# A change to a kernel

A Trainium2 kernel in Tile. Each change is traced through the code before it is run; then its result is given, and at the end why.

## The inputs

From the reference program:

~~~python
kernel_name = 'mk_recurrent_d1_jaxref_r8_95ae8a'
_drawn_inputs = setup_inputs
def setup_inputs(seed: int=0):
    np.random.seed(seed)
    _w = jnp.asarray
    def _L0_attn_setup():
        import jax, jax.numpy as jnp
        import numpy as np
        D_MODEL, N_HEADS, LATENT, ROPE = (512, 128, 64, 64)
        HEAD_DIM = D_MODEL // N_HEADS
        B, S = (2, 128)
        key = jax.random.key(seed)
        ks = jax.random.split(key, 9)
        def w(k, i, o):
            return jax.random.normal(k, (i, o), dtype=jnp.float32) * (1.0 / np.sqrt(i))
        return {'x': jax.random.normal(ks[0], (B, S, D_MODEL), dtype=jnp.float32), 'Wq_down': w(ks[1], D_MODEL, LATENT), 'Wq_up': w(ks[2], LATENT, N_HEADS * HEAD_DIM), 'Wq_rope': w(ks[3], D_MODEL, N_HEADS * ROPE), 'Wkv_down': w(ks[4], D_MODEL, LATENT), 'Wk_up': w(ks[5], LATENT, N_HEADS * HEAD_DIM), 'Wv_up': w(ks[6], LATENT, N_HEADS * HEAD_DIM), 'Wk_rope': w(ks[7], D_MODEL, ROPE), 'Wo': w(ks[8], N_HEADS * HEAD_DIM, D_MODEL)}
    _L0_attn_in = _L0_attn_setup()
    def _L0_ffn_setup():
        import jax, jax.numpy as jnp
        import numpy as np
        LORA_SCALING = 1.0 / 2.0
        def _qlora_linear(x, wq, A, B):
            w = jnp.tile(wq, (1, 4))
            base = x @ w.T
            lora = x @ A.T @ B.T
            return base + lora * LORA_SCALING
        key = jax.random.key(seed)
        ks = jax.random.split(key, 10)
        d, h, r = (512, 1376, 2)
        return {'x': jax.random.normal(ks[0], (16, 1, d), dtype=jnp.float32), 'w1q': jax.random.normal(ks[1], (h, d // 4), dtype=jnp.float32) * 0.02, 'a1': jax.random.normal(ks[2], (r, d), dtype=jnp.float32) * 0.02, 'b1': jax.random.normal(ks[3], (h, r), dtype=jnp.float32) * 0.02, 'w3q': jax.random.normal(ks[4], (h, d // 4), dtype=jnp.float32) * 0.02, 'a3': jax.random.normal(ks[5], (r, d), dtype=jnp.float32) * 0.02, 'b3': jax.random.normal(ks[6], (h, r), dtype=jnp.float32) * 0.02, 'w2q': jax.random.normal(ks[7], (d, h // 4), dtype=jnp.float32) * 0.02, 'a2': jax.random.normal(ks[8], (r, h), dtype=jnp.float32) * 0.02, 'b2': jax.random.normal(ks[9], (d, r), dtype=jnp.float32) * 0.02}
    _L0_ffn_in = _L0_ffn_setup()
    _d = {'L0_attn_x': _L0_attn_in['x'], 'L0_attn_Wq_down': _L0_attn_in['Wq_down'], 'L0_attn_Wq_up': _L0_attn_in['Wq_up'], 'L0_attn_Wq_rope': _L0_attn_in['Wq_rope'], 'L0_attn_Wkv_down': _L0_attn_in['Wkv_down'], 'L0_attn_Wk_up': _L0_attn_in['Wk_up'], 'L0_attn_Wv_up': _L0_attn_in['Wv_up'], 'L0_attn_Wk_rope': _L0_attn_in['Wk_rope'], 'L0_attn_Wo': _L0_attn_in['Wo'], 'L0_ffn_w1q': _L0_ffn_in['w1q'], 'L0_ffn_a1': _L0_ffn_in['a1'], 'L0_ffn_b1': _L0_ffn_in['b1'], 'L0_ffn_w3q': _L0_ffn_in['w3q'], 'L0_ffn_a3': _L0_ffn_in['a3'], 'L0_ffn_b3': _L0_ffn_in['b3'], 'L0_ffn_w2q': _L0_ffn_in['w2q'], 'L0_ffn_a2': _L0_ffn_in['a2'], 'L0_ffn_b2': _L0_ffn_in['b2']}
    _x0 = _d['L0_attn_x']
    _d['L0_attn_x'] = jax.random.normal(jax.random.fold_in(jax.random.key(seed), 1), (8, 256, 512), dtype=_x0.dtype)
    del _x0
    return _d
def setup_inputs(seed=0):
    import zlib
    import numpy as np
    out = dict(_drawn_inputs(seed))
    spreads = {}
    factors = {}
    for name, (base, spread) in spreads.items():
        noise = np.random.default_rng([zlib.crc32(name.encode()), seed]).standard_normal(out[name].shape)
        drawn = base * np.exp(spread * noise) if base else spread * noise
        out[name] = jnp.asarray(drawn.astype(out[name].dtype))
    for name, factor in factors.items():
        out[name] = (out[name] * factor).astype(out[name].dtype)
    return out
~~~

## The kernel

This version passes the check below. Parts that the changes do not touch are left out, as marked.

~~~python
from contextlib import ExitStack
import concourse.bass as bass
import concourse.tile as tile
from concourse import mybir
from concourse.bass import ds
from concourse.masks import make_identity
from concourse._compat import with_exitstack
F32 = mybir.dt.float32
I32 = mybir.dt.int32
AF = mybir.ActivationFunctionType
ALU = mybir.AluOpType
AX = mybir.AxisListType
PSUM = bass.MemoryType.PSUM
P = 128
B, S, D = 8, 256, 512
NT = B * S
KT = D // P
H, HD, R, LAT = 128, 4, 64, 64
NG, NI = 8, 8
TB = 512
NTB = NT // TB
F = 1376
FQ = F // 4
CH = [(0, 128), (128, 128), (256, 88)]
NCH = 11
EPS = 1e-5
QSCALE = float((HD + R) ** -0.5)
@with_exitstack
def mla_ffn_gate_kernel(
# ... lines 30 to 38 left out
    kmask: bass.AP,
    w1t: bass.AP,
    w3t: bass.AP,
    a13: bass.AP,
    b13: bass.AP,
    w2t: bass.AP,
    a2: bass.AP,
    b2: bass.AP,
    out: bass.AP,
):
    nc = tc.nc
    ctx.enter_context(tc.manual_schedule())
    def pool(name, bufs, stack=ctx, **kw):
        return stack.enter_context(tc.tile_pool(name=name, bufs=bufs, **kw))
    const = pool("const", 1)
    ident = const.tile([P, P], F32, name="ident")
    make_identity(nc, ident)
    wup_sb = const.tile([P, 4, P], F32, name="wup_sb")
    wv_sb = const.tile([P, 4, P], F32, name="wv_sb")
    mask_sb = const.tile([P, 8], F32, name="mask_sb")
    sides_sb = const.tile([P, 2], F32, name="sides_sb")
    vpads = [const.tile([P, 8, 4, 32], F32, name=f"vpad{n}") for n in range(2)]
    dram = pool("dram", 1, space=bass.MemoryType.DRAM)
    xs_d = [dram.tile([P, 7, 2, S], F32, name=f"xs_d{n}") for n in range(NTB)]
    cs_d = [dram.tile([P, TB], F32, name=f"cs_d{n}") for n in range(NTB)]
    krs_d = [dram.tile([R, TB], F32, name=f"kr_d{n}") for n in range(NTB)]
    sums_d = [dram.tile([P, 4, 2, P], F32, name=f"sums_d{n}") for n in range(32)]
    gates_d = [dram.tile([P, D], F32, name=f"gate_d{n}") for n in range(NT // P)]
    actp = pool("act", 4)
    wp = pool("wrope", 2)
    qcp = pool("qc", 2)
    qrp = pool("qr", 4)
    vp = pool("v", 2)
    wsp = pool("wsum", 2)
    xsp = pool("xsum", 1)
    qtp = pool("qt", 1)
    ps_all = pool("ps", 8, space=PSUM)
    def bank(name):
        return ps_all.tile([P, 512], F32, tag="b", name=name)
# ... lines 78 to 81 left out
    def load_act(b):
        if b < B:
            acts[b] = actp.tile([P, 3, S], F32, tag="act", name=f"act_{b}")
            cols = ds(b % 2 * S, S)
            nc.sync.dma_start(out=acts[b][:, 0, :], in_=cs_d[b // 2][:, cols])
            kr = krs_d[b // 2].rearrange("(a i) s -> i a s", a=2)[:, :, cols]
            for r in range(4):
                nc.sync.dma_start(out=acts[b][32 * r : 32 * r + 32, 1:3, :], in_=kr)
    def load_rope(j):
        if j < units:
            t = wp.tile([P, KT, 4 * R], F32, tag="w", name=f"w_{j}")
            sg, u = j // 4 % 8, j % 4
            nc.sync.dma_start(out=t, in_=w_rope[sg, u // 2][:, :, ds(u % 2 * 4 * R, 4 * R)])
            ropes[j] = t
    def sum_w(j):
        if j < units:
            t = wsp.tile([P, 4, 2, P], F32, tag="ws", name=f"ws_{j}")
            if j < 32:
# ... lines 100 to 103 left out
                nc.gpsimd.tensor_sub(t[:, 3], q(0, 1), t[:, 1])
                nc.sync.dma_start(out=sums_d[j], in_=t)
            else:
                nc.sync.dma_start(out=t, in_=sums_d[j % 32])
            wsums[j] = t
    def sum_x(p, xnT):
        q = lambda k, e: xnT[:, 2 * k : 2 * k + 2, ds(e * S, S)]
        for i, of in ((0, q(0, 0)), (1, q(1, 0)), (2, q(1, 1))):
            nc.sync.dma_start(out=xs_d[p][:, i], in_=of)
        t = {i: xsp.tile([P, 2, S], F32, tag=f"x{i}", name=f"xt{i}_{p}") for i in range(3, 7)}
        for i, one, two in (
            (3, q(0, 1), q(0, 0)),
            (4, q(1, 1), t[3]),
            (5, q(1, 1), q(0, 1)),
            (6, q(1, 0), t[4]),
        ):
            nc.gpsimd.tensor_sub(t[i], one, two)
            nc.sync.dma_start(out=xs_d[p][:, i], in_=t[i])
    def load_xs(p):
        if p < B // 2:
            xsums[p] = {}
            for i in (0, 4, 5, 3, 1, 6, 2):
                xsums[p][i] = xsp.tile([P, 2, S], F32, tag=f"x{i}", name=f"x{i}_{p}")
                nc.sync.dma_start(out=xsums[p][i], in_=xs_d[p][:, i])
    def on_columns(to, w, x, start, stop):
        for t in range(4):
            tile_ = slice(32 * t, 32 * t + 32)
            nc.tensor.matmul(to[tile_], w[:, tile_], x, start=start, stop=stop, skip_group_check=True)
    def product(bank_, w, x, first):
        for c in range(2):
            on_columns(bank_, w[:, c], x[:, c], first and c == 0, c == 1)
    class Project:
        def __init__(self, j):
            self.j = j
            self.n, self.u = 2 * (j // 4), j % 4
            w, self.s = ropes[j], wsums[j]
            self.a = lambda a, k: w[:, 2 * k : 2 * k + 2, a::2]
            self.x = xsums[j // 32]
            if self.u == 0:
                for n in (self.n, self.n + 1):
                    qrs[n] = qrp.tile([P, 2, 8, 4, 32], F32, tag="qr", name=f"qr_{n}")
            self.banks = []
            self.e = [qtp.tile([P, S], F32, tag=f"e{i}", name=f"e{i}_{j}") for i in range(4)]
        def out(self, a, e):
            return qrs[self.n + e][:, a, :, self.u, :]
        def split(self, t):
            return t.rearrange("p (q i) -> p q i", i=32)
        def first(self):
            for i, (w, x) in enumerate(
                ((self.a(0, 0), 0), (self.s[:, 1], 4), (self.s[:, 2], 5), (self.s[:, 0], 3))
            ):
                self.banks.append(bank(f"q{i}_{self.j}")[:, 0:S])
                product(self.banks[i], w, self.x[x], True)
        def take(self, i):
            nc.scalar.copy(self.e[i], self.banks[i])
        def join(self):
            m1, m6, m7, m5 = self.e
            nc.gpsimd.tensor_add(m6, m6, m1)
            nc.gpsimd.tensor_add(m7, m7, m6)
            nc.gpsimd.tensor_add(self.out(1, 1), self.split(m7), self.split(m5))
        def second(self):
            for i, w, x in ((0, self.a(0, 1), 1), (2, self.a(1, 1), 6), (3, self.s[:, 3], 2)):
                product(self.banks[i], w, self.x[x], False)
            nc.scalar.copy(self.out(0, 0), self.split(self.banks[0]))
        def end(self):
            nc.vector.tensor_add(self.out(1, 0), self.split(self.e[1]), self.split(self.banks[2]))
            nc.vector.tensor_add(self.out(0, 1), self.split(self.e[1]), self.split(self.banks[3]))
        def all(self):
            self.first()
            for i in (0, 2, 3, 1):
                self.take(i)
            self.join()
            self.second()
            self.end()
    class Prepare:
        def __init__(self, p, g):
            self.p, self.g = p, g
            self.qk = [bank(f"q{'qk'[k]}_{p}_{g}") for k in range(2)]
            for t in range(4):
                to = slice(32 * t, 32 * t + 32)
                for e in range(2):
                    for k in range(2):
                        rows = slice(64 * k, 64 * k + 64)
                        nc.tensor.matmul(
                            self.qk[k][to, ds(e * S, S)],
                            wup_sb[rows, g, to],
                            acts[2 * p + e][rows, 0, :],
                            start=True,
                            stop=True,
                        )
        def take(self):
            qc = qcp.tile([P, 2, S], F32, tag="qc", name=f"qc_{self.p}_{self.g}")
            nc.scalar.copy(qc.rearrange("p e s -> p (e s)"), self.qk[0])
            kc = qcp.tile([P, 2, S], F32, tag="kc", name=f"kc_{self.p}_{self.g}")
            nc.scalar.mul(kc.rearrange("p e s -> p (e s)"), self.qk[1], QSCALE)
            for e in range(2):
                qks[2 * self.p + e, self.g] = qc[:, e], kc[:, e]
    def spread(n):
        b, sg = blocks[n]
        qcm = qcp.tile([P, 8, 4, 32], F32, tag="qcm", name=f"qcm_{n}")
        nc.gpsimd.tensor_mul(
            qcm,
            qks[b, sg // 2][0].rearrange("p (q i) -> p q i", i=32).unsqueeze(2).to_broadcast([P, 8, 4, 32]),
            mask_sb[:, ds(4 * (sg % 2), 4)].unsqueeze(1).unsqueeze(3).to_broadcast([P, 8, 4, 32]),
        )
        qcms[n] = qcm
    def values(b):
        vall = vp.tile([P, 8, 8, 4, HD], F32, tag="vall", name=f"vall_{b}")
        flat = vall.rearrange("p k s r d -> p (k s r d)")
        for half in range(2):
            ps = bank(f"vps_{b}_{half}")
            for k in range(4):
                for t in range(4):
                    nc.tensor.matmul(
                        ps[32 * t : 32 * t + 32, ds(k * P, P)],
                        acts[b][:, 0, ds((4 * half + k) * 32, 32)],
                        wv_sb[:, t, :],
                        start=True,
                        stop=True,
                    )
            nc.scalar.copy(flat[:, ds(half * 512, 512)], ps)
        valls[b] = vall
    def place_values(n):
        b, sg = blocks[n]
        vpad = vpads[sg % 2]
        for t in range(4):
            rows = slice(32 * t, 32 * t + 32)
            nc.gpsimd.tensor_copy(vpad[rows, :, :, 8 * t + 4 * (sg % 2) :][..., :4], valls[b][rows, :, sg])
        vpad_of[n] = vpad
    def first_phase(between):
        st = ExitStack()
        fw = pool("fw", 1, st)
        wdn_sb = fw.tile([P, KT, P], F32, name="wdn_sb")
        ck_sb = fw.tile([P, KT, P], F32, name="ck_sb")
        cks_sb = fw.tile([P, 1], F32, name="cks_sb")
        w1_sb = fw.tile([P, NCH, P], F32, name="w1_sb")
        w3_sb = fw.tile([P, NCH, P], F32, name="w3_sb")
        b13_sb = fw.tile([98, NCH, P], F32, name="b13_sb")
        w2_sb = fw.tile([P, 3, D], F32, name="w2_sb")
        a2_sb = fw.tile([P, 4, 3, 32], F32, name="a2_sb")
        f1 = pool("f1", 1, st)
        f2 = pool("f2", 2, st)
        xts, xns, xnT, xsum, mids = {}, {}, {}, {}, {}
        def load_x(tb):
            xts[tb] = []
            for n in range(4):
                t = f1.tile([P, D], F32, tag="xt", name=f"xt_{tb}_{n}", bufs=6)
                nc.sync.dma_start(out=t, in_=x[ds(tb * TB + n * P, P), :])
                xts[tb].append(t)
        def load_chunks(to, of):
            of = of.rearrange("p (q f) -> p q f", q=4)
            nc.sync.dma_start(
                out=to[:, 0:8].rearrange("p (q n) m -> p q (n m)", q=4), in_=of[:, :, 0:256]
            )
            nc.sync.dma_start(out=to[:, 8:11, 0:88], in_=of[:, 0:3, 256:344])
            nc.sync.dma_start(
                out=to[:, 8:10, 96:128],
                in_=of[:, 3, 256:320].rearrange("p (m i) -> p m i", m=2),
            )
            nc.sync.dma_start(out=to[:, 10, 96:120], in_=of[:, 3, 320:344])
        for t in (w1_sb, w3_sb, b13_sb):
            nc.gpsimd.memset(t[:, 8:11, 88:96], 0.0)
            nc.gpsimd.memset(t[:, 10, 120:128], 0.0)
        load_x(0)
        with tc.tile_pool(name="ckr", bufs=1) as ckr:
            kr_raw = ckr.tile([P, KT, R], F32, name="kr_raw")
            a_raw = ckr.tile([P, KT, 34], F32, name="a_raw")
            nc.sync.dma_start(out=kr_raw, in_=w_kr.rearrange("(c p) m -> p c m", p=P)[:, :, 0:R])
            nc.sync.dma_start(out=a_raw, in_=a13.rearrange("(c p) m -> p c m", p=P))
            nc.gpsimd.memset(ck_sb, 0.0)
            nc.gpsimd.memset(cks_sb, QSCALE)
            kr_eo = kr_raw.rearrange("p c (h i a) -> p c h i a", h=2, a=2)
            for j in range(4):
                nc.gpsimd.memset(cks_sb[32 * j : 32 * j + 2], 0.5)
                nc.gpsimd.tensor_copy(
                    ck_sb[:, :, ds(32 * j, 2)], a_raw[:, :, ds(32 * (j % 2), 2)]
                )
                nc.gpsimd.tensor_copy(
                    ck_sb[:, :, ds(32 * j + 2, 16)], kr_eo[:, :, j % 2, :, j // 2]
                )
        nc.sync.dma_start(out=wdn_sb, in_=w_down.rearrange("(c p) m -> p c m", p=P))
        for n in range(2):
            for k in range(2):
                load_chunks(
                    b13_sb[64 * n + 32 * k : 64 * n + 32 * k + 2], b13[32 * k : 32 * k + 2, :]
                )
        load_chunks(w1_sb, w1t)
        load_chunks(w3_sb, w3t)
        load_x(1)
        def norm(tb):
            mv = f2.tile([P, 4, 2], F32, tag="mv", name=f"mv_{tb}")
            for n in range(4):
                s6 = f2.tile([P, 6], F32, tag="st", name=f"st_{tb}_{n}")
                nc.vector.bn_stats(s6, xts[tb][n])
                nc.vector.bn_aggr(mv[:, n, :], s6)
            ve = f2.tile([P, 4], F32, tag="ve", name=f"ve_{tb}")
            nc.vector.tensor_scalar_add(ve, mv[:, :, 1], EPS)
            i0 = f2.tile([P, 4], I32, tag="i0", name=f"i0_{tb}")
            nc.vector.tensor_single_scalar(i0, ve.bitcast(I32), 1, ALU.logical_shift_right)
            r0 = f2.tile([P, 4], I32, tag="r0", name=f"r0_{tb}")
            nc.vector.tensor_scalar(r0, i0, -1.0, float(0x5F3759DF), ALU.mult, ALU.add)
            r = r0.bitcast(F32)
            e = f2.tile([P, 4], F32, tag="e", name=f"e_{tb}")
            for step in range(3):
                new = f2.tile([P, 4], F32, tag=f"r{step}", name=f"r_{tb}_{step}")
                if tb == 0:
                    nc.vector.scalar_tensor_tensor(e, r, -0.5, r, ALU.mult, ALU.mult)
                    nc.vector.scalar_tensor_tensor(e, e, 1.0, ve, ALU.mult, ALU.mult)
                    nc.vector.scalar_tensor_tensor(new, e, 1.5, r, ALU.add, ALU.mult)
                else:
                    nc.gpsimd.tensor_mul(e, r, r)
                    nc.gpsimd.tensor_mul(e, e, ve)
                    nc.gpsimd.tensor_scalar(e, e, -0.5, 1.5, ALU.mult, ALU.add)
                    nc.gpsimd.tensor_mul(new, e, r)
                r = new
            off = f2.tile([P, 4], F32, tag="off", name=f"off_{tb}")
            if tb:
                nc.gpsimd.tensor_mul(off, mv[:, :, 0], r)
                nc.gpsimd.tensor_scalar(off, off, -1.0, None, ALU.mult)
            return mv, r, off
        def norm_rest(tb, mv, rstd, off):
            xns[tb] = xts[tb]
            for n, xn in enumerate(xts[tb]):
                one = rstd[:, n : n + 1]
                if tb:
                    nc.scalar.activation(xn, xn, AF.Identity, bias=off[:, n : n + 1], scale=one)
                else:
                    nc.vector.tensor_scalar(xn, xn, mv[:, n, 0:1], one, ALU.subtract, ALU.mult)
        def turn(tb):
            a = f1.tile([P, KT, TB], F32, tag="act1", name=f"act1_{tb}")
            xnT[tb] = a
            for n in range(4):
                pt = bank(f"xpt_{tb}_{n}")
                for c in range(KT):
                    nc.tensor.transpose(pt[:, ds(c * P, P)], xns[tb][n][:, ds(c * P, P)], ident)
                pt = pt.rearrange("p (c s) -> p c s", c=KT)
                if n % 2 == 0:
                    nc.scalar.copy(a[:, 0:KT, ds(n * P, P)], pt)
                else:
                    nc.vector.tensor_copy(a[:, 0:KT, ds(n * P, P)], pt)
            xs = f2.tile([P, TB], F32, tag="xs", name=f"xs_{tb}")
            xs2 = f1.tile([P, TB], F32, tag="tmp", name=f"xs2_{tb}")
            nc.vector.tensor_add(xs, a[:, 0, :], a[:, 1, :])
            nc.gpsimd.tensor_add(xs2, a[:, 2, :], a[:, 3, :])
            nc.vector.tensor_add(xs, xs, xs2)
            xsum[tb] = xs
        def over_xn(tb, name, weights):
            ps = bank(f"{name}_{tb}")
            for cols in (ds(0, S), ds(S, S)) if name == "pm" and tb == 0 else (ds(0, TB),):
                for c in range(KT):
                    on_columns(
                        ps[:, cols], weights[:, c, :], xnT[tb][:, c, cols], c == 0, c == KT - 1
                    )
            return ps
        def narrow(tb):
            mid = f2.tile([P, TB], F32, tag="mid", name=f"mid_{tb}")
            nc.vector.tensor_scalar_mul(mid, over_xn(tb, "pm", ck_sb), cks_sb[:, 0:1])
            mids[tb] = mid
            for j in range(4):
                nc.sync.dma_start(
                    out=krs_d[tb][ds(16 * j, 16), :], in_=mid[32 * j + 2 : 32 * j + 18, :]
                )
        def down(tb):
            c = f1.tile([P, TB], F32, tag="tmp", name=f"c_{tb}")
            nc.scalar.copy(c, over_xn(tb, "pp", wdn_sb))
            nc.sync.dma_start(out=cs_d[tb], in_=c)
            sum_x(tb, xnT[tb])
        sets, hTs, h4s, mid2ps = {}, {}, {}, {}
        def pair(u):
            return [2 * (i % 4) + i // 4 if i < 8 else i for i in range(2 * u, min(2 * u + 2, NCH))]
        def low(tb, u):
            sets[tb, u] = []
            for i, c in enumerate(pair(u)):
                for k in range(2):
                    ps = bank(f"p{'xy'[k]}_{tb}_{u}_{i}")
                    r = slice(64 * i + 32 * k, 64 * i + 32 * k + 2)
                    nc.tensor.matmul(
                        ps, b13_sb[r, c], mids[tb][r], start=True, stop=False, skip_group_check=True
                    )
                    sets[tb, u].append(ps)
        def main(tb, u):
            n = u // 2
            if u % 2 == 0:
                hTs[tb, n] = f2.tile([P, 4, TB], F32, tag="hT", name=f"hT_{tb}_{n}")
            h = hTs[tb, n]
            for i, c in enumerate(pair(u)):
                px, py = sets[tb, u][2 * i : 2 * i + 2]
                on_columns(px, w1_sb[:, c], xsum[tb], False, True)
                on_columns(py, w3_sb[:, c], xsum[tb], False, True)
                gate = f2.tile([P, TB], F32, tag="gate", name=f"gate_{tb}_{u}_{i}")
                nc.scalar.activation(gate, px, AF.Silu)
                if c < 8:
                    nc.vector.tensor_mul(h[:, c // 2, :], gate, py)
                else:
                    m = c - 8
                    nc.vector.tensor_mul(h[0:96, m, :], gate[0:96], py[0:96])
                    nc.vector.tensor_mul(
                        h[32 * m : 32 * m + 32, 3, :], gate[96:128], py[96:128]
                    )
        def fold(tb, n):
            rows = CH[n][1]
            h = hTs[tb, n]
            if n == 0:
                h4s[tb] = f1.tile([P, 3, TB], F32, tag="h4", name=f"h4_{tb}")
            if n == 2:
                nc.gpsimd.memset(h4s[tb][64:96, n, :], 0.0)
            h4 = h4s[tb][:rows, n, :]
            h4b = f1.tile([P, TB], F32, tag="h4b", name=f"h4b_{tb}_{n}")
            nc.gpsimd.tensor_add(h4, h[:rows, 0, :], h[:rows, 1, :])
            nc.gpsimd.tensor_add(h4b[:rows], h[:rows, 2, :], h[:rows, 3, :])
            nc.gpsimd.tensor_add(h4, h4, h4b[:rows])
        def low_out(tb, n):
            rows = CH[n][1]
            h = hTs.pop((tb, n))
            if n == 0:
                mid2ps[tb] = bank(f"pm2_{tb}")
            for q in range(4):
                nc.tensor.matmul(
                    mid2ps[tb][32 * q : 32 * q + 32, :],
                    a2_sb[:rows, q, n, :],
                    h[:rows, q, :],
                    start=(n == 0),
                    stop=(n == 2),
                )
            if n == 2:
                m2 = mid2ps.pop(tb)
                to = h4s[tb][96:128, n, :]
                nc.scalar.mul(to, m2[0:32], 0.5)
                for q in range(1, 4):
                    nc.vector.scalar_tensor_tensor(
                        to, m2[32 * q : 32 * q + 32], 0.5, to, ALU.mult, ALU.add
                    )
        def gate_out(tb):
            pfs = [bank(f"pf_{tb}_{n}") for n in range(4)]
            for ks in ((0, 1), (2,)):
                for n in range(4):
                    for k in ks:
                        on_columns(
                            pfs[n], h4s[tb][:, k, ds(n * P, P)], w2_sb[:, k, :], k == 0, k == 2
                        )
            for n in range(4):
                gs = f2.tile([P, D], F32, tag="gs", name=f"gs_{tb}_{n}")
                nc.scalar.activation(gs, pfs[n], AF.Silu)
                nc.sync.dma_start(out=gates_d[4 * tb + n], in_=gs)
        idle = bank("idle")
        for n in range(48):
            nc.tensor.transpose(idle[:, ds(n % 4 * P, P)], ident, ident)
        norm_rest(0, *norm(0))
        turn(0)
        narrow(0)
        between(0)
        for to, of in ((a2_sb, a2), (w2_sb, w2t), (w2_sb[96:98, 2, :], b2[0:2, :])):
            nc.sync.dma_start(out=to, in_=of)
        down(0)
        for tb in range(NTB):
            more = tb + 1 < NTB
            for u in range(6):
                low(tb, u)
                main(tb, u)
                if u in (2, 4):
                    fold(tb, u // 2 - 1)
                    low_out(tb, u // 2 - 1)
                if u == 1 and more:
                    stats = norm(tb + 1)
                if u == 4 and more:
                    norm_rest(tb + 1, *stats)
                if u == 1 and tb + 2 < NTB:
                    load_x(tb + 2)
                if tb == NTB - 2 and u == 1:
                    between(1)
                if u == 5:
                    fold(tb, 2)
                if not more:
                    between(u + 2)
            if more:
                turn(tb + 1)
                low_out(tb, 2)
                narrow(tb + 1)
                down(tb + 1)
            else:
                low_out(tb, 2)
            gate_out(tb)
        nc.scalar.activation(cks_sb, cks_sb, AF.Exp)
        between(8)
        st.close()
    def set_up():
        raw = qrp.tile([P, 2, 8, 4, 32], F32, tag="qr", name="raw")
        raw = raw.rearrange("p a q u i -> p (a q u i)")
        up_raw, v_raw = raw[:, 0 : 8 * P], raw[:, 8 * P : 8 * P + H * HD]
        nc.sync.dma_start(out=up_raw, in_=w_up.rearrange("l g m -> l (g m)"))
        nc.sync.dma_start(out=v_raw[64:128, :], in_=w_v)
        for t in range(4):
            nc.sync.dma_start(out=mask_sb[32 * t : 32 * t + 32, :], in_=kmask[0:32, :])
        nc.gpsimd.memset(wv_sb[0:64], 0.0)
        up = up_raw.rearrange(
            "l (g h u z j i d) -> l g h u z j i d", g=4, h=2, u=2, z=2, i=2, d=HD
        )
        vr = v_raw.rearrange("l (s u j i d) -> l s u j i d", s=8, u=2, i=2, d=HD)
        for r in range(4):
            for h in range(2):
                to = slice(32 * r + 16 * h, 32 * r + 16 * h + 16)
                of = up[:, :, h, r % 2, 0, :, r // 2, :]
                nc.gpsimd.tensor_copy(wup_sb[:, :, to].rearrange("l g (j d) -> l g j d", d=HD), of)
            for t in range(4):
                nc.gpsimd.tensor_copy(
                    wv_sb[64:128, t, :].rearrange("l (s r d) -> l s r d", s=8, d=HD)[:, :, r],
                    vr[64:128, :, r % 2, t, r // 2, :],
                )
        nc.vector.tensor_reduce(
            sides_sb, mask_sb.rearrange("p (n e) -> p e n", e=2), AX.X, ALU.add
        )
        for n, v in enumerate(vpads):
            nc.gpsimd.memset(v, 0.0)
            for t in range(4):
                nc.gpsimd.memset(v[32 * t : 32 * t + 32, :, :, 8 * t + 4 - 4 * n :][..., :4], 1.0)
    def between(step):
        if step == 0:
            set_up()
        elif step == 1:
            load_act(0)
            load_act(1)
            for j in range(2):
                load_rope(j)
        elif step == 2:
            load_xs(0)
            for j in range(2):
                sum_w(j)
            Prepare(0, 0).take()
            spread(0)
        elif step == 3:
            values(0)
            values(1)
            place_values(0)
        elif step < 8:
            Project(step - 4).all()
            load_rope(step - 2)
            if step < 6:
                sum_w(step - 2)
        else:
            sum_w(4)
            sum_w(5)
            load_act(2)
            load_act(3)
# ... lines 547 to 551 left out
    wo_sb = w2p.tile([P, KT, D], F32, name="wo_sb")
    wo = w_o.rearrange("(c e u t i d) m -> e u t i d c m", e=2, u=2, t=4, i=2, d=HD)
    for r in range(4):
        for t in range(4):
            for e in range(2):
                p = 32 * r + 8 * t + 4 * e
                nc.sync.dma_start(out=wo_sb[p : p + 4], in_=wo[e, r % 2, t, r // 2])
    tp = pool("pt", 3)
    scs, nmxs, prs, pts, accs, outT = {}, {}, {}, {}, {}, {}
    def score(n, f):
        b, sg = blocks[n]
        qcm, qr, kc, a = qcms[n], qrs[n], qks[b, sg // 2][1], acts[b]
        sc = [bank(f"sc_{n}_{f}_{r}").rearrange("p (h k) -> p h k", h=2) for r in range(4)]
        for part in range(3):
            for h in range(2):
                q = 2 * f + h
                for r in range(4):
                    rows = slice(32 * r, 32 * r + 32)
                    if part == 0:
                        lhs, rhs = qcm[rows, q], kc[rows, :]
                    else:
                        lhs, rhs = qr[rows, part - 1, q], a[rows, part, :]
                    nc.tensor.matmul(
                        sc[r][:, h, :],
                        lhs.rearrange("p t i -> p (t i)"),
                        rhs,
                        start=(part == 0 and h == 0),
                        stop=(part == 2),
                        skip_group_check=True,
                    )
        scs[n, f] = sc
    def maxima(n, f):
        nmx = smp.tile([P, 4, 2], F32, tag="nmx", name=f"nmx_{n}_{f}")
        for r in range(4):
            nc.vector.tensor_reduce(nmx[:, r, :], scs[n, f][r], AX.X, ALU.max, negate=True)
        nmxs[n, f] = nmx
    def exponentials(n, f, r):
        p = prp.tile([P, 2, S], F32, tag="pr", name=f"pr_{n}_{f}_{r}")
        for h in range(2):
            nc.scalar.activation(
                p[:, h, :], scs[n, f][r][:, h, :], AF.Exp, bias=nmxs[n, f][:, r, h : h + 1]
            )
        prs[n, f, r] = p
    def transpose(n, f, r):
        if f % 2 == 0:
            pts[n, f // 2, r] = tp.tile([P, 8, 4, 32], F32, tag=f"pt{r}", name=f"pt_{n}_{f}_{r}")
        nc.vector.transpose(
            pts[n, f // 2, r].rearrange("p k q i -> p q k i")[:, ds(2 * (f % 2), 2)],
            prs.pop((n, f, r)).rearrange("p h (k j) -> p h k j", j=32),
        )
# ... lines 602 to 618 left out
    def gather(n, cols=ds(0, S)):
        b, sg = blocks[n]
        if n not in accs:
            accs[n] = [
                smp.tile([P, S], F32, tag=f"acc{what}{sg % 2}{b % 2}", name=f"acc{what}_{n}", bufs=1)
# ... lines 624 to 634 left out
    def normalize(n, cols=ds(0, S)):
        b, sg = blocks[n]
        x, y = accs[n - 2]
        if sg == 1 and b not in outT:
            outT[b] = op.tile([P, 4, S], F32, tag="outT", name=f"outT_{b}", bufs=3)
        if n not in recs:
            recs[n] = smp.tile([P, S], F32, tag="rec", name=f"rec_{n}", bufs=1)
# ... lines 642 to 649 left out
    def load_out(b, n, spare=False):
        g, xr = (
            prp.tile([P, D], F32, tag="pr", name=f"{what}_{b}_{n}")
            if spare
            else op.tile([P, D], F32, tag=what, name=f"{what}_{b}_{n}", bufs=1)
            for what in ("g", "xr")
        )
        nc.sync.dma_start(out=g, in_=gates_d[2 * b + n])
        nc.sync.dma_start(out=xr, in_=x[ds(b * S + n * P, P), :])
        gxs[b, n] = g, xr
    pos = {}
    def put(b, n, chunks):
        if (b, n) not in pos:
            pos[b, n] = bank(f"po_{b}_{n}")
        for c in chunks:
            on_columns(
                pos[b, n], outT[b][:, c, ds(n * P, P)], wo_sb[:, c, :], c == 0, c == KT - 1
            )
    def give(b, n, engine=nc.gpsimd, parts=1):
        g, xr = gxs.pop((b, n))
        for i in range(parts):
            cols = ds(i * (D // parts), D // parts)
            nc.vector.tensor_mul(g[:, cols], pos[b, n][:, cols], g[:, cols])
            engine.tensor_add(g[:, cols], g[:, cols], xr[:, cols])
            nc.sync.dma_start(out=out[ds(b * S + n * P, P), cols], in_=g[:, cols])
    def finish(b, n):
        put(b, n, range(KT))
        give(b, n)
# ... lines 678 to 775 left out
    def upper(w):
        o = np.zeros((LAT, NG, 2, 64), f)
        o[..., :32] = w.reshape(LAT, NG, 2, 32)
        return o.reshape(LAT, NG, P)
# ... lines 780 to 786 left out
    b13 = np.zeros((34, F), f)
# ... lines 788 to 811 left out
def kernel(**inputs):
# ... lines 813 to 818 left out
    for name, a in _layouts(inputs).items():
        a = _np.ascontiguousarray(a)
        arrays[f"in_{name}_dram"] = a
        args.append(nc.dram_tensor(f"in_{name}_dram", a.shape, F32, kind="ExternalInput").ap())
    args.append(nc.dram_tensor("out_0_dram", (NT, D), F32, kind="ExternalOutput").ap())
# ... lines 824 to 828 left out
~~~

## The check

Each version is built for the chip and then run in the instruction-level simulator with its race detector on. The run must end, and the outputs must be finite and agree with the reference within bounds. A version can fail by a data race, a semaphore race, a deadlock, NaN or inf, wrong values, a read of memory that it has not written, or a refusal by the build. The simulator fills memory that was never written with NaN and refuses most reads of bytes that still belong to an earlier tile. Tile gives a tile its slot at its first write; tiles of one tag take their slots in the order in which the code first writes them, while other ready work may be reordered; a deadlock over slots is found when the kernel is built. The race detector takes semaphore waits and drains, with what follows from them, as order. Queue order serves between TensorE's matmuls and transposes, except in the row-tile case below; on another engine it does not order a compute instruction's write after an earlier compute instruction's read, whatever the distance. It also counts as data races, when nothing orders them, two engines on one PSUM bank and 32-partition quadrant, reads included; two matmuls from different row tiles of one tiling mode into one bank and quadrant; and two Pool instructions in which different Q7 cores both read or both write the same 16 partitions, the cores being counted from each operand's start partition. A wait on an engine's compute instruction covers its earlier compute instructions. Most reads of SBUF or PSUM bytes last written under another tensor's name are refused, padding included.

## Change 1, to the kernel above

~~~diff
--- before.py
+++ after.py
@@ -61,6 +61,7 @@
     dram = pool("dram", 1, space=bass.MemoryType.DRAM)
     xs_d = [dram.tile([P, 7, 2, S], F32, name=f"xs_d{n}") for n in range(NTB)]
     cs_d = [dram.tile([P, TB], F32, name=f"cs_d{n}") for n in range(NTB)]
+    low_d = [dram.tile([2, TB], F32, name=f"low_d{n}") for n in range(NTB)]
     krs_d = [dram.tile([R, TB], F32, name=f"kr_d{n}") for n in range(NTB)]
     sums_d = [dram.tile([P, 4, 2, P], F32, name=f"sums_d{n}") for n in range(32)]
     gates_d = [dram.tile([P, D], F32, name=f"gate_d{n}") for n in range(NT // P)]
@@ -238,30 +239,40 @@
         cks_sb = fw.tile([P, 1], F32, name="cks_sb")
         w1_sb = fw.tile([P, NCH, P], F32, name="w1_sb")
         w3_sb = fw.tile([P, NCH, P], F32, name="w3_sb")
-        b13_sb = fw.tile([98, NCH, P], F32, name="b13_sb")
+        bcol_sb = fw.tile([P, 2, NCH], F32, name="bcol_sb")
         w2_sb = fw.tile([P, 3, D], F32, name="w2_sb")
         a2_sb = fw.tile([P, 4, 3, 32], F32, name="a2_sb")
         f1 = pool("f1", 1, st)
         f2 = pool("f2", 2, st)
-        xts, xns, xnT, xsum, mids = {}, {}, {}, {}, {}
+        xts, xns, xnT, xsum, lows = {}, {}, {}, {}, {}
         def load_x(tb):
             xts[tb] = []
             for n in range(4):
                 t = f1.tile([P, D], F32, tag="xt", name=f"xt_{tb}_{n}", bufs=6)
                 nc.sync.dma_start(out=t, in_=x[ds(tb * TB + n * P, P), :])
                 xts[tb].append(t)
-        def load_chunks(to, of):
+        def by_chunks(to, of):
             of = of.rearrange("p (q f) -> p q f", q=4)
-            nc.sync.dma_start(
-                out=to[:, 0:8].rearrange("p (q n) m -> p q (n m)", q=4), in_=of[:, :, 0:256]
-            )
-            nc.sync.dma_start(out=to[:, 8:11, 0:88], in_=of[:, 0:3, 256:344])
-            nc.sync.dma_start(
-                out=to[:, 8:10, 96:128],
-                in_=of[:, 3, 256:320].rearrange("p (m i) -> p m i", m=2),
-            )
-            nc.sync.dma_start(out=to[:, 10, 96:120], in_=of[:, 3, 320:344])
-        for t in (w1_sb, w3_sb, b13_sb):
+            for q in (0, 2):
+                yield (
+                    to[:, 2 * q : 2 * q + 4].rearrange("p (q n) m -> p q (n m)", q=2),
+                    of[:, q : q + 2, 0:256],
+                )
+            yield to[:, 8:11, 0:88], of[:, 0:3, 256:344]
+            yield to[:, 8:10, 96:128], of[:, 3, 256:320].rearrange("p (m i) -> p m i", m=2)
+            yield to[:, 10:11, 96:120], of[:, 3:4, 320:344]
+        def load_chunks(engine, to, of):
+            for one, two in by_chunks(to, of):
+                engine.dma_start(out=one, in_=two)
+        rows = f1.tile([P, 3 * TB], F32, tag="h4", name="rows")[:, 0:F]
+        nc.scalar.dma_start(out=rows[64:65], in_=w1t[0:1, :])
+        nc.scalar.dma_start(out=rows[96:97], in_=w3t[0:1, :])
+        nc.scalar.dma_start(out=rows[0:34], in_=b13)
+        others = f2.tile([P, TB], F32, tag="gate", name="others")[:, 0:P]
+        nc.gpsimd.memset(others, 1.0)
+        nc.gpsimd.memset(others[:, 0:1], 0.0)
+        nc.gpsimd.memset(bcol_sb, 0.0)
+        for t in (w1_sb, w3_sb):
             nc.gpsimd.memset(t[:, 8:11, 88:96], 0.0)
             nc.gpsimd.memset(t[:, 10, 120:128], 0.0)
         load_x(0)
@@ -282,20 +293,19 @@
                     ck_sb[:, :, ds(32 * j + 2, 16)], kr_eo[:, :, j % 2, :, j // 2]
                 )
         nc.sync.dma_start(out=wdn_sb, in_=w_down.rearrange("(c p) m -> p c m", p=P))
-        for n in range(2):
-            for k in range(2):
-                load_chunks(
-                    b13_sb[64 * n + 32 * k : 64 * n + 32 * k + 2], b13[32 * k : 32 * k + 2, :]
-                )
-        load_chunks(w1_sb, w1t)
-        load_chunks(w3_sb, w3t)
+        for k, (w_sb, wt) in enumerate(((w1_sb, w1t), (w3_sb, w3t))):
+            load_chunks(nc.scalar, w_sb[0:1], b13[32 * k : 32 * k + 1, :])
+            load_chunks(nc.sync, w_sb[1:128], wt[1:128, :])
         load_x(1)
+        mvs = {}
+        def norm_part(tb, n):
+            if n == 0:
+                mvs[tb] = f2.tile([P, 4, 2], F32, tag="mv", name=f"mv_{tb}")
+            s6 = f2.tile([P, 6], F32, tag="st", name=f"st_{tb}_{n}")
+            nc.vector.bn_stats(s6, xts[tb][n])
+            nc.vector.bn_aggr(mvs[tb][:, n, :], s6)
         def norm(tb):
-            mv = f2.tile([P, 4, 2], F32, tag="mv", name=f"mv_{tb}")
-            for n in range(4):
-                s6 = f2.tile([P, 6], F32, tag="st", name=f"st_{tb}_{n}")
-                nc.vector.bn_stats(s6, xts[tb][n])
-                nc.vector.bn_aggr(mv[:, n, :], s6)
+            mv = mvs[tb]
             ve = f2.tile([P, 4], F32, tag="ve", name=f"ve_{tb}")
             nc.vector.tensor_scalar_add(ve, mv[:, :, 1], EPS)
             i0 = f2.tile([P, 4], I32, tag="i0", name=f"i0_{tb}")
@@ -316,8 +326,9 @@
                     nc.gpsimd.tensor_scalar(e, e, -0.5, 1.5, ALU.mult, ALU.add)
                     nc.gpsimd.tensor_mul(new, e, r)
                 r = new
-            off = f2.tile([P, 4], F32, tag="off", name=f"off_{tb}")
+            off = None
             if tb:
+                off = f2.tile([P, 4], F32, tag="off", name=f"off_{tb}")
                 nc.gpsimd.tensor_mul(off, mv[:, :, 0], r)
                 nc.gpsimd.tensor_scalar(off, off, -1.0, None, ALU.mult)
             return mv, r, off
@@ -337,15 +348,16 @@
                 for c in range(KT):
                     nc.tensor.transpose(pt[:, ds(c * P, P)], xns[tb][n][:, ds(c * P, P)], ident)
                 pt = pt.rearrange("p (c s) -> p c s", c=KT)
-                if n % 2 == 0:
+                if tb or n % 2 == 0:
                     nc.scalar.copy(a[:, 0:KT, ds(n * P, P)], pt)
                 else:
                     nc.vector.tensor_copy(a[:, 0:KT, ds(n * P, P)], pt)
-            xs = f2.tile([P, TB], F32, tag="xs", name=f"xs_{tb}")
+            xs = [f1.tile([P, TB], F32, tag=f"xs{k}", name=f"xs{k}_{tb}") for k in range(2)]
             xs2 = f1.tile([P, TB], F32, tag="tmp", name=f"xs2_{tb}")
-            nc.vector.tensor_add(xs, a[:, 0, :], a[:, 1, :])
+            nc.vector.tensor_add(xs[0], a[:, 0, :], a[:, 1, :])
             nc.gpsimd.tensor_add(xs2, a[:, 2, :], a[:, 3, :])
-            nc.vector.tensor_add(xs, xs, xs2)
+            nc.vector.tensor_add(xs[0], xs[0], xs2)
+            nc.scalar.copy(xs[1], xs[0])
             xsum[tb] = xs
         def over_xn(tb, name, weights):
             ps = bank(f"{name}_{tb}")
@@ -358,7 +370,13 @@
         def narrow(tb):
             mid = f2.tile([P, TB], F32, tag="mid", name=f"mid_{tb}")
             nc.vector.tensor_scalar_mul(mid, over_xn(tb, "pm", ck_sb), cks_sb[:, 0:1])
-            mids[tb] = mid
+            nc.sync.dma_start(out=low_d[tb], in_=mid[1:34:32, :])
+            lows[tb] = []
+            for k in range(2):
+                t = f1.tile([P, TB], F32, tag=f"low{k}", name=f"low{k}_{tb}")
+                nc.sync.dma_start(out=t, in_=low_d[tb][k : k + 1, :].to_broadcast([P, TB]))
+                lows[tb].append(t)
+                nc.scalar.copy(xsum[tb][k][0:1], mid[32 * k : 32 * k + 1])
             for j in range(4):
                 nc.sync.dma_start(
                     out=krs_d[tb][ds(16 * j, 16), :], in_=mid[32 * j + 2 : 32 * j + 18, :]
@@ -368,38 +386,40 @@
             nc.scalar.copy(c, over_xn(tb, "pp", wdn_sb))
             nc.sync.dma_start(out=cs_d[tb], in_=c)
             sum_x(tb, xnT[tb])
-        sets, hTs, h4s, mid2ps = {}, {}, {}, {}
+        hTs, h4s, mid2ps = {}, {}, {}
         def pair(u):
             return [2 * (i % 4) + i // 4 if i < 8 else i for i in range(2 * u, min(2 * u + 2, NCH))]
-        def low(tb, u):
-            sets[tb, u] = []
-            for i, c in enumerate(pair(u)):
-                for k in range(2):
-                    ps = bank(f"p{'xy'[k]}_{tb}_{u}_{i}")
-                    r = slice(64 * i + 32 * k, 64 * i + 32 * k + 2)
-                    nc.tensor.matmul(
-                        ps, b13_sb[r, c], mids[tb][r], start=True, stop=False, skip_group_check=True
-                    )
-                    sets[tb, u].append(ps)
         def main(tb, u):
             n = u // 2
             if u % 2 == 0:
                 hTs[tb, n] = f2.tile([P, 4, TB], F32, tag="hT", name=f"hT_{tb}_{n}")
             h = hTs[tb, n]
-            for i, c in enumerate(pair(u)):
-                px, py = sets[tb, u][2 * i : 2 * i + 2]
-                on_columns(px, w1_sb[:, c], xsum[tb], False, True)
-                on_columns(py, w3_sb[:, c], xsum[tb], False, True)
-                gate = f2.tile([P, TB], F32, tag="gate", name=f"gate_{tb}_{u}_{i}")
-                nc.scalar.activation(gate, px, AF.Silu)
-                if c < 8:
-                    nc.vector.tensor_mul(h[:, c // 2, :], gate, py)
-                else:
+            chunks = pair(u)
+            gates, ups = [], []
+            for i, c in enumerate(chunks):
+                px, py = (bank(f"p{'xy'[k]}_{tb}_{u}_{i}") for k in range(2))
+                on_columns(px, w1_sb[:, c], xsum[tb][0], True, True)
+                on_columns(py, w3_sb[:, c], xsum[tb][1], True, True)
+                gates.append(f2.tile([P, TB], F32, tag="gate", name=f"gate_{tb}_{u}_{i}"))
+                ups.append((py, h[:, c // 2, :] if i == 0 and u < 5 and c < 8 else py))
+                nc.vector.scalar_tensor_tensor(
+                    gates[i], lows[tb][0], bcol_sb[:, 0, c : c + 1], px, ALU.mult, ALU.add
+                )
+                nc.scalar.activation(gates[i], gates[i], AF.Silu)
+                nc.vector.scalar_tensor_tensor(
+                    ups[i][1], lows[tb][1], bcol_sb[:, 1, c : c + 1], py, ALU.mult, ALU.add
+                )
+            for c, gate, (py, up) in zip(chunks, gates, ups):
+                if c >= 8:
                     m = c - 8
                     nc.vector.tensor_mul(h[0:96, m, :], gate[0:96], py[0:96])
                     nc.vector.tensor_mul(
                         h[32 * m : 32 * m + 32, 3, :], gate[96:128], py[96:128]
                     )
+                elif up is py:
+                    nc.vector.tensor_mul(h[:, c // 2, :], gate, py)
+                else:
+                    nc.gpsimd.tensor_mul(up, gate, up)
         def fold(tb, n):
             rows = CH[n][1]
             h = hTs[tb, n]
@@ -446,10 +466,64 @@
                 nc.scalar.activation(gs, pfs[n], AF.Silu)
                 nc.sync.dma_start(out=gates_d[4 * tb + n], in_=gs)
         idle = bank("idle")
-        for n in range(48):
-            nc.tensor.transpose(idle[:, ds(n % 4 * P, P)], ident, ident)
+        def warm(count):
+            for n in range(count):
+                nc.tensor.transpose(idle[:, ds(n % 4 * P, P)], ident, ident)
+        warm(16)
+        firsts = []
+        spots = [(slice(0, 3), slice(0, 88)), (slice(0, 2), slice(96, 128)), (slice(2, 3), slice(96, 120))]
+        for k in range(2):
+            to = f2.tile([P, 4, TB], F32, tag="hT", name=f"first_{k}")
+            to = to.rearrange("p a m -> p (a m)")[:, 0 : NCH * P].rearrange("p (c m) -> p c m", m=P)
+            of = slice(64 + 32 * k, 65 + 32 * k)
+            for i, (one, two) in enumerate(by_chunks(to, rows[of])):
+                if i < 2:
+                    ps = bank(f"first_{k}_{i}").rearrange("p (q m) -> p q m", q=2)
+                else:
+                    if i == 2:
+                        third = bank(f"first_{k}_2")[:, 0 : 3 * P]
+                        third = third.rearrange("p (c m) -> p c m", m=P)
+                    ps = third[:, spots[i - 2][0], spots[i - 2][1]]
+                nc.tensor.matmul(
+                    ps, others[of], two, start=True, stop=True, skip_group_check=True
+                )
+                nc.scalar.copy(one, ps)
+            firsts.append(to)
+        ps = bank("bcol")[:, 0 : 2 * NCH].rearrange("p (k c) -> p k c", k=2)
+        for k in range(2):
+            r = slice(32 * k, 32 * k + 2)
+            second = ident[r, 32 * k + 1 : 32 * k + 2]
+            for c in range(NCH):
+                q, n = (c // 2, c % 2) if c < 8 else (c - 8, 2)
+                one = rows[r, ds(q * FQ + n * P, CH[n][1])]
+                nc.tensor.matmul(ps[0 : CH[n][1], k, c : c + 1], one, second, start=True, stop=True)
+                if c >= 8:
+                    m = 32 if c < 10 else 24
+                    one = rows[r, ds(3 * FQ + 256 + 32 * (c - 8), m)]
+                    nc.tensor.matmul(
+                        ps[96 : 96 + m, k, c : c + 1], one, second, start=True, stop=True
+                    )
+        for p_, c_ in (
+            (slice(0, P), slice(0, 8)),
+            (slice(0, 88), slice(8, 11)),
+            (slice(96, 128), slice(8, 10)),
+            (slice(96, 120), slice(10, 11)),
+        ):
+            nc.scalar.copy(bcol_sb[p_, :, c_], ps[p_, :, c_])
+        warm(8)
+        def less_first(k):
+            w_sb = (w1_sb, w3_sb)[k]
+            for one, two in (
+                (w_sb[:, 0:8], firsts[k][:, 0:8]),
+                *((w_sb[:, 8:11][:, a, b], firsts[k][:, 8:11][:, a, b]) for a, b in spots),
+            ):
+                nc.gpsimd.tensor_sub(one, one, two)
+        for n in range(4):
+            norm_part(0, n)
         norm_rest(0, *norm(0))
+        less_first(0)
         turn(0)
+        less_first(1)
         narrow(0)
         between(0)
         for to, of in ((a2_sb, a2), (w2_sb, w2t), (w2_sb[96:98, 2, :], b2[0:2, :])):
@@ -458,12 +532,13 @@
         for tb in range(NTB):
             more = tb + 1 < NTB
             for u in range(6):
-                low(tb, u)
                 main(tb, u)
                 if u in (2, 4):
                     fold(tb, u // 2 - 1)
                     low_out(tb, u // 2 - 1)
-                if u == 1 and more:
+                if u < 4 and more:
+                    norm_part(tb + 1, u)
+                if u == 3 and more:
                     stats = norm(tb + 1)
                 if u == 4 and more:
                     norm_rest(tb + 1, *stats)
@@ -477,8 +552,8 @@
                     between(u + 2)
             if more:
                 turn(tb + 1)
+                narrow(tb + 1)
                 low_out(tb, 2)
-                narrow(tb + 1)
                 down(tb + 1)
             else:
                 low_out(tb, 2)
~~~

### Trace

1. Hunks in order.
- a. New DRAM tiles `low_d[tb]`, [2, 512].
- b. `b13_sb` becomes `bcol_sb` [128, 2, 11]. New `rows` (f1, tag h4) and `others` (f2, tag gate); `by_chunks` yields five pieces.
- c. Partition 0 of `w1_sb`/`w3_sb` is loaded from `b13` rows 0/32, partitions 1..127 from `w1t`/`w3t`.
- d. `norm_part` is split off; `off` exists only for tb>0.
- e. `turn` makes `xs0`, `xs1` (f1).
- f. `narrow` fills `low_d` and `low0/1` and overwrites row 0 of both `xs`.
- g. `low` is removed; `main` uses single-matmul groups plus `scalar_tensor_tensor`.
- h. Set-up matmuls `first_k_i` and `bcol`, then `less_first`.
- i. `norm` moves to u == 3; `narrow` moves before `low_out(tb, 2)`.

2. Algebra. Chunk output is Σp w[p,f]·xs[p,t] + b0[f]·mid0[t] + b1[f]·mid1[t]. `xs` is the sum of four chunks of a layer-normed row without affine, so Σp xs[p,t] ≈ 0. Hence xs0 = −Σ(p≥1) xs[p], and the base term equals Σ(p≥1)(w[p]−w[0])·xs[p].
- `first` = `others[of]`ᵀ·`rows[of]`: out[m] = others[m]·w0, which is 0 for m=0 and w0 otherwise. `less_first` therefore keeps b0 in row 0.
- `xsum[k][0:1]` receives `mid[32k]`, the first rank column times 0.5.
- `mid[1:34:32]` selects rows 1 and 33, the second rank. `bcol` uses `ident[32k:32k+2, 32k+1]` = (0,1), selecting b13 row 32k+1.
The residual of Σxs is fp32 rounding times |w0| ≈ 0.02, negligible. The identity holds.

3. Chunk layout. `to[:, 2q:2q+4]` for q=0,2 covers c 0..3 and 4..7, so c = 2q+n, matching `q, n = (c // 2, c % 2)`. For c≥8: q=c−8, n=2, offset q·344+256, width 88. The tail offset is 3·344+256+32·(c−8) = 1288, 1320, 1352; the last with m=24 ends at 1376 = F, in bounds. `spots` equal pieces three to five: shapes [3,88], [2,32], [1,24].

4. Unwritten reads in set-up. `rows` has partitions 0..33, 64 and 96 written over all 1376 columns; reads touch 0:2, 32:34, 64, 96 only. `others` is fully memset in its 128 columns. The `third` bank is copied only at the spots written. The four `bcol_sb` copies take 0:128×0:8, 0:88×8:11, 96:128×8:10 and 96:120×10, exactly the matmul outputs; `memset(bcol_sb, 0.0)` fills the gaps. `less_first` reads the same spots of `firsts`. Columns 88:96 of `w_sb` are memset on all partitions, 0 included. No stale byte is read here.

5. Slots. `rows` holds the single h4 slot until the last `bcol` matmul; `h4_0` comes at `fold(0,0)`, later. `first_0/1` take both hT slots and are freed by `less_first(0/1)`, before `main(0,0)`. `others` is freed after the `first` matmuls. Banks: `idle` stays live through `warm(8)`; `first_0_0..first_1_2` and `bcol` make 1+6+1 = 8 of 8. Then `xpt_0_0` reuses a freed bank. In the loop `mid2ps` plus four px/py banks per u make five. At the tb end `mid2ps` is live across four `xpt` and `pm`, each released by copies issued before `low_out(tb,2)`. No cycle forms.

6. `xt` with bufs=6. `load_x(tb+2)` is issued at u == 1 as before. At tb=0: xt_0 was released in `turn(0)`, xt_1 holds four, so xt_2_0/1 get slots and xt_2_2/3 wait for `turn(1)`. Is a sync DMA that `turn(1)` needs queued behind them? `lows[0]` were issued in `narrow(0)`, before them. `norm_part(1,u)` reads xt_1, already loaded. `between(1)` falls at tb=2, where no load_x is issued. `narrow(1)` DMAs follow `turn(1)`. The stall resolves.

7. Row tiles in the `first` banks. Each bank belongs to one k, so its matmuls all read partition 64 (k=0) or 96 (k=1). The three writes into `third` share one row tile, and each `scalar.copy` is a same-bank pair of two engines, which Tile serializes. That closes.

8. Row tiles in `bcol`. `ps = bank("bcol")[:, 0 : 2 * NCH]` is one bank for both k. Operands: `one = rows[r, ...]`, `second = ident[r, ...]`, with `r = slice(32 * k, 32 * k + 2)`. The Trainium skill, "TensorE: Matmul & The Clock Gate", states that the row position of a tile is the operands' start partition. So k=0 runs in row tile 0 and k=1 in row tile 32, both with K=2.
- k=0, c=7: partitions 0:128, column 7, K=2, M=128.
- k=0, c=10: partitions 0:88 and 96:120, column 10.
- k=1, c=0: partitions 0:128, column 11, K=2, M=128, the same tiling mode as k=0, c=0..7, all four quadrants.
- k=1, c=10: partitions 96:120, column 21, the same mode as k=0, c=10.
All lie in one 2 KiB bank.

9. What orders k=1 after k=0? Both are TensorE instructions, and Tile gives two TensorE writes queue order only, which the check accepts except across row tiles. The columns are disjoint. The k=1 inputs are `rows` (ACT-queue DMAs) and `ident`; waits on them do not follow from any k=0 matmul. The `scalar.copy` calls into `bcol_sb` come after both loops, so no other engine's access sits between the two groups. The Trainium skill, "PSUM — Partial Sum Buffer", states that different row tiles may not access one bank at once and that software must synchronise them. The check counts this pair as a data race. By contrast the removed `low` and the kept `Prepare` (`self.qk[k]`) give each row tile a bank of its own. The race is present on every schedule.

10. `narrow`. `low_d` is written, then read by broadcast DMA, a RAW edge on a DRAM tile. The source `mid[1:34:32, :]` steps partitions in dim 0 of a DMA pattern; whether the builder accepts that stride is not shown. `scalar.copy(xsum[1][0:1], mid[32:33])` has a single input and starts on quadrant boundaries. `low0/1` and `xs0/1` with one slot each are rewritten only after `main(tb,5)`.

11. `main`. Each `scalar_tensor_tensor` has one PSUM tensor input (px or py); `lows` and the `bcol_sb` pointer start at partition 0. In-place fp32 writes to `py` are legal for VectorE. `gpsimd.tensor_mul(up, gate, up)` runs only when `up` is the SBUF slice of `h`, all operands from partition 0. u=0: chunks 0,2; u=3: 5,7; u=4: 8,9 use `py`; u=5: chunk 10. Two gates per u fit two slots. Every matmul has start=True in its own bank, with one column tile per quadrant.

12. Space. Removed per partition: `b13_sb` 5632 B, `xs` 4096 B. Added: `xs0/1` 4096, `low0/1` 4096, `bcol_sb` about 128. Net is about −1.4 KiB. `_layouts`, `kernel` and part of `sum_w` are left out.

13. Weighing. Arithmetic, coverage and slots close. The certain fault is step 9: matmuls from row tiles 0 and 32 write the `bcol` bank in the same quadrants with only queue order between them, early in set-up. A build refusal of a new operand form (step 10) would come earlier but is only possible. The forecast is a data race.

Verdict before the run: it fails with a data race (chance of passing: 14 in 100).

### Result

The version failed with a data race.

~~~text
PsumBankConflict: PSUM bank conflict (core 0): PE WRITE(bcol_297) and the earlier PE WRITE(bcol_297) both use PSUM bank 3, partitions 0-31, and nothing orders them: the earlier instruction is PE instruction #39 and engine PE is only synchronized with PE instructions through #25. PSUM collision: two Tensor Engine matmuls from different row tiles (stationary operands at SBUF partitions 0 and 32, tiling mode 32x128) write the same PSUM bank quadrant (partitions 0-87 and 0-127) without ordering. The PE array runs different row tiles of one tiling mode concurrently; on trn2 this is NRT error 1004 (PSUM_COLLISION) at 4 or more fp32 columns per matmul and silently wrong sums at 1-2 columns.
Prior Instruction I-310 :  PE Matmult out=[dt.float32@bcol_297_set+10:[[512, 88], [1, 1]]] in=[dt.float32@ident_60_set+1:[[128, 2], [1, 1]], dt.float32@rows_181_set+944:[[1536, 2], [1, 88]]] start_tensor_calc=True stop_tensor_calc=True tile_size=(32, 128) tile_position=(0, 0) 
Current Instruction I-312 :  PE Matmult out=[dt.float32@bcol_297_set+11:[[512, 128], [1, 1]]] in=[dt.float32@ident_60_set+4129:[[128, 2], [1, 1]], dt.float32@rows_181_set+49152:[[1536, 2], [1, 128]]] start_tensor_calc=True stop_tensor_calc=True tile_size=(32, 128) tile_position=(32, 0) 
~~~

## Trying a fix

Steps 8 and 9 found this fault: instructions I-310 (k=0, c=10, tile position (0, 0)) and I-312 (k=1, c=0, position (32, 0)) both write `bcol_297` in PSUM bank 3, synchronized only through #25. A repair must give each `k` its own bank.

~~~diff
--- before.py
+++ after.py
@@ -490,5 +490,5 @@
                 nc.scalar.copy(one, ps)
             firsts.append(to)
-        ps = bank("bcol")[:, 0 : 2 * NCH].rearrange("p (k c) -> p k c", k=2)
+        cols_ps = [bank(f"bcol_{k}")[:, 0:NCH] for k in range(2)]
         for k in range(2):
             r = slice(32 * k, 32 * k + 2)
@@ -497,10 +497,12 @@
                 q, n = (c // 2, c % 2) if c < 8 else (c - 8, 2)
                 one = rows[r, ds(q * FQ + n * P, CH[n][1])]
-                nc.tensor.matmul(ps[0 : CH[n][1], k, c : c + 1], one, second, start=True, stop=True)
+                nc.tensor.matmul(
+                    cols_ps[k][0 : CH[n][1], c : c + 1], one, second, start=True, stop=True
+                )
                 if c >= 8:
                     m = 32 if c < 10 else 24
                     one = rows[r, ds(3 * FQ + 256 + 32 * (c - 8), m)]
                     nc.tensor.matmul(
-                        ps[96 : 96 + m, k, c : c + 1], one, second, start=True, stop=True
+                        cols_ps[k][96 : 96 + m, c : c + 1], one, second, start=True, stop=True
                     )
         for p_, c_ in (
@@ -510,5 +512,6 @@
             (slice(96, 120), slice(10, 11)),
         ):
-            nc.scalar.copy(bcol_sb[p_, :, c_], ps[p_, :, c_])
+            for k in range(2):
+                nc.scalar.copy(bcol_sb[p_, k, c_], cols_ps[k][p_, c_])
         warm(8)
         def less_first(k):
~~~

Each of the two banks now receives matmuls from one row tile only. Set-up asks for nine banks of eight, but the `first_k_i` banks are released by scalar copies that come earlier in the code, so the ninth needs no later work. The copies read exactly the written spots. The remaining risk is a fault later in the run that the early race hid, in `narrow`, `main` or `less_first`; the arithmetic and slots there appear to close. Chance of passing: 77 in 100.

The patched version passed the check.

The run confirms that a bank per `k` removes the reported race and that the ninth set-up bank causes no deadlock or wrong value; the patched version was not run on a chip. The patch cures the fault and keeps the whole change. The sentence before it that a repair must give each `k` its own bank is too strict: a wait that orders the k=1 matmuls after the k=0 matmuls would also remove the race. The patch gives up the shared bank: eight scalar copies replace four, and one `bcol_{k}` tile waits for an earlier bank's release. No other printed place shows the slip.

## Why change 1 failed

The rule comes from the message and from the Trainium skill, "PSUM — Partial Sum Buffer": different row tiles of one tiling mode must not write one bank and quadrant at the same time, and software has to synchronise them. Before the change, `low` gave each `b13_sb` matmul a bank of its own.

On a chip, that page reports silently wrong sums at 1-2 fp32 columns per matmul, and these matmuls write one column (chip not run).

The trace in hindsight. Steps 8 and 9 decided it. Step 8 lists both reported matmuls, though it pairs k=1, c=0 with k=0, c=0..7; the message shows the 88-wide one also in mode 32x128. The doubt of step 10 is settled for the build: `mid[1:34:32, :]` was accepted, and the patched version keeps it. Step 2 took the meaning of the `b13`, `w1t` and `w3t` rows from the left-out `_layouts`; the patched version agrees with it in the simulator. No second fault showed.

To carry over. When a change packs the outputs of several small-K matmuls into one PSUM bank, compare the start partitions of their operands: matmuls from different row tiles of one tiling mode that write the same quadrants need separate PSUM tiles, or a wait or an explicit drain between them, even with disjoint columns.
